# A change to a kernel

A Trainium2 kernel in raw Bass. Each change is traced through the code before it is run; then its result is given, and at the end why.

## The kernel

This version passes the check below.

~~~python
from contextlib import ExitStack
import concourse.bass as bass
from concourse import mybir
from concourse.bass import IndirectOffsetOnAxis
P = 128
QUAD = 32
NQ = P // QUAD
def slots(features):
    return -(-features // NQ)
def dlrm_tower(nc, dense_t, ids, tables, w1p, w2, small, y):
    fp32 = mybir.dt.float32
    ALU = mybir.AluOpType
    ACT = mybir.ActivationFunctionType
    F = len(tables)
    D = tables[0].shape[1]
    B = ids.shape[0]
    TILES = B // P
    DENSE = dense_t.shape[0]
    JQ = slots(F)
    H1, H2 = w2.shape
    C1, C2 = H1 // P, H2 // P
    GF = 3
    GROUPS = F // GF
    FOURS = P // NQ
    CHUNK = 8
    CHUNKS = FOURS // CHUNK
    with ExitStack() as ctx:
        def sb(name, shape, dt=fp32):
            return ctx.enter_context(nc.sbuf_tensor(name, shape, dt))
        def pb(name, shape):
            return ctx.enter_context(nc.psum_tensor(name, shape, fp32))
        def sem(name):
            return ctx.enter_context(nc.semaphore(name))
        ids_sb = sb("ids_sb", [P, TILES, F], mybir.dt.int32)
        ident = sb("ident", [P, P])
        rows = sb("rows", [P, TILES, F, D])
        emb_t = sb("emb_t", [D, 2, FOURS, NQ, QUAD])
        pairs = sb("pairs", [P, 2, JQ, P])
        w1_sb = sb("w1_sb", [P, JQ, H1])
        w2_sb = sb("w2_sb", [P, C1, H2])
        small_sb = sb("small_sb", [P, C1 + 2 * C2])
        b1_sb, b2_sb, w3_sb = small_sb[:, :C1], small_sb[:, C1:C1 + C2], small_sb[:, C1 + C2:]
        h1 = sb("h1", [P, C1, P])
        h2 = sb("h2", [P, C2, P])
        y_sb = sb("y_sb", [1, B])
        rows_t_ps = [pb(f"rows_t_ps{k}", [P, 512]) for k in range(2)]
        gram_ps = [pb(f"gram_ps{k}", [P, CHUNK, P]) for k in range(2)]
        h1_ps = pb("h1_ps", [P, C1, P])
        h2_ps = pb("h2_ps", [P, 512])
        y_ps = h2_ps[0:1, C2 * P:(C2 + 1) * P]
        ids_in = sem("ids_in")
        dense_in = sem("dense_in")
        w1_in = sem("w1_in")
        w2_in = sem("w2_in")
        small_in = sem("small_in")
        ident_clear = sem("ident_clear")
        ident_ready = sem("ident_ready")
        gathered = [[sem(f"gathered_{t}_{g}") for g in range(GROUPS)] for t in range(TILES)]
        padded = sem("padded")
        rows_transposed = sem("rows_transposed")
        emb_t_ready = sem("emb_t_ready")
        gram_done = sem("gram_done")
        pairs_by_dve = sem("pairs_by_dve")
        pairs_by_act = sem("pairs_by_act")
        h1_done = sem("h1_done")
        h1_ready = sem("h1_ready")
        h2_done = sem("h2_done")
        h2_ready = sem("h2_ready")
        y_done = sem("y_done")
        y_ready = sem("y_ready")
        y_out = sem("y_out")
        DVE_MOVES = [(q, r) for q in (0, 1) for r in range(NQ)]
        ACT_MOVES = [(q, r) for q in (2, 3) for r in range(NQ)]
        def move_pairs(t, c, q, r):
            first = 1 if r == 0 else 0
            n = (F - 1 - r) // NQ + 1 - first
            j0 = r + NQ * first
            grams = gram_ps[(t * CHUNKS + c) % 2]
            src = grams[QUAD * q:QUAD * (q + 1), :, QUAD * q + j0:QUAD * q + j0 + NQ * (n - 1) + 1:NQ]
            s0 = QUAD * q + CHUNK * c
            dst = pairs[QUAD * r:QUAD * (r + 1), t % 2, first:first + n, s0:s0 + CHUNK]
            return dst, src.rearrange("p s j -> p j s")
        block = ctx.enter_context(nc.Block())
        @block.sync
        def _(sp):
            sp.dma_start(ids_sb[:], ids.rearrange("(t p) f -> p t f", p=P)).then_inc(ids_in, 16)
            sp.dma_start(small_sb[:], small).then_inc(small_in, 16)
            sp.dma_start(w1_sb[:], w1p.rearrange("s p n -> p s n")).then_inc(w1_in, 16)
            sp.dma_start(w2_sb[:], w2.rearrange("(c p) n -> p c n", p=P)).then_inc(w2_in, 16)
            sp.wait_ge(padded, 1)
            for t in range(TILES):
                if t >= 2:
                    sp.wait_ge(h1_done, t - 1)
                    sp.wait_ge(dense_in, 16 * t)
                sp.dma_start(pairs[0:DENSE, t % 2, 0, :], dense_t[:, t * P:(t + 1) * P]).then_inc(dense_in, 16)
            sp.wait_ge(y_ready, TILES)
            sp.dma_start(y, y_sb[:]).then_inc(y_out, 16)
            sp.wait_ge(y_out, 16)
        @block.gpsimd
        def _(pool):
            nc.gpsimd.memset(ident[:], 0.0).then_inc(ident_clear, 1)
            pool.wait_ge(ident_clear, 1)
            nc.gpsimd.affine_select(out=ident[:], in_=ident[:], compare_op=ALU.not_equal, fill=1.0, base=0,
                                    pattern=[[-1, P]], channel_multiplier=1).then_inc(ident_ready, 1)
            pool.wait_ge(ids_in, 16)
            for t in range(TILES):
                for f in range(F):
                    nc.gpsimd.indirect_dma_start(
                        rows[:, t, f, :], None, tables[f],
                        IndirectOffsetOnAxis(ap=ids_sb[:, t, f:f + 1], axis=0),
                    ).then_inc(gathered[t][f // GF], 16)
        @block.tensor
        def _(pe):
            for t in range(TILES):
                for g in range(GROUPS):
                    n = t * GROUPS + g
                    pe.wait_ge(gathered[t][g], 16 * GF)
                    if n == 0:
                        pe.wait_ge(ident_ready, 1)
                    if n >= 2:
                        pe.wait_ge(emb_t_ready, n - 1)
                    for k in range(GF):
                        last = nc.tensor.transpose(rows_t_ps[n % 2][:, k * P:(k + 1) * P],
                                                   rows[:, t, g * GF + k, :], ident[:])
                    last.then_inc(rows_transposed, 1)
                pe.wait_ge(emb_t_ready, GROUPS * (t + 1))
                if t == 0:
                    pe.wait_ge(padded, 1)
                for c in range(CHUNKS):
                    n = t * CHUNKS + c
                    if n >= 2:
                        pe.wait_ge(pairs_by_dve, n - 1)
                        pe.wait_ge(pairs_by_act, n - 1)
                    for s in range(CHUNK):
                        four = emb_t[:, t % 2, c * CHUNK + s, :, :]
                        last = nc.tensor.matmul(gram_ps[n % 2][:, s, :], four.rearrange("d q f -> d (q f)"),
                                                four.rearrange("d q f -> d (q f)"), start=True, stop=True)
                    last.then_inc(gram_done, 1)
                pe.wait_ge(pairs_by_dve, CHUNKS * (t + 1))
                pe.wait_ge(pairs_by_act, CHUNKS * (t + 1))
                pe.wait_ge(dense_in, 16 * (t + 1) if t >= 2 else 32)
                if t == 0:
                    pe.wait_ge(w1_in, 16)
                else:
                    pe.wait_ge(h1_ready, t)
                for c in range(C1):
                    for s in range(JQ):
                        last = nc.tensor.matmul(h1_ps[:, c, :], w1_sb[:, s, c * P:(c + 1) * P],
                                                pairs[:, t % 2, s, :], start=(s == 0), stop=(s == JQ - 1))
                last.then_inc(h1_done, 1)
                pe.wait_ge(h1_ready, t + 1)
                if t == 0:
                    pe.wait_ge(w2_in, 16)
                    pe.wait_ge(small_in, 16)
                else:
                    pe.wait_ge(y_ready, t)
                for c in range(C2):
                    for k in range(C1):
                        last = nc.tensor.matmul(h2_ps[:, c * P:(c + 1) * P], w2_sb[:, k, c * P:(c + 1) * P],
                                                h1[:, k, :], start=(k == 0), stop=(k == C1 - 1))
                last.then_inc(h2_done, 1)
                pe.wait_ge(h2_ready, t + 1)
                for k in range(C2):
                    last = nc.tensor.matmul(y_ps, w3_sb[:, k:k + 1], h2[:, k, :],
                                            start=(k == 0), stop=(k == C2 - 1))
                last.then_inc(y_done, 1)
        @block.vector
        def _(dve):
            nc.vector.memset(emb_t[:, :, :, :, F:QUAD], 0.0)
            nc.vector.memset(pairs[:, :, 0, :], 0.0)
            nc.vector.memset(pairs[:, :, JQ - 1, :], 0.0).then_inc(padded, 1)
            dve.wait_ge(padded, 1)
            for t in range(TILES):
                if t >= 2:
                    dve.wait_ge(gram_done, CHUNKS * (t - 1))
                for g in range(GROUPS):
                    n = t * GROUPS + g
                    dve.wait_ge(rows_transposed, n + 1)
                    dst = emb_t[:, t % 2, :, :, g * GF:(g + 1) * GF].rearrange("d s q f -> d f q s")
                    src = rows_t_ps[n % 2][:, 0:GF * P].rearrange("d (f q s) -> d f q s", f=GF, q=NQ)
                    nc.vector.tensor_copy(dst, src).then_inc(emb_t_ready, 1)
                if t >= 2:
                    dve.wait_ge(h1_done, t - 1)
                for c in range(CHUNKS):
                    dve.wait_ge(gram_done, t * CHUNKS + c + 1)
                    for q, r in DVE_MOVES:
                        dst, src = move_pairs(t, c, q, r)
                        last = nc.vector.tensor_copy(dst, src)
                    last.then_inc(pairs_by_dve, 1)
        @block.scalar
        def _(act):
            act.wait_ge(padded, 1)
            act.wait_ge(small_in, 16)
            for t in range(TILES):
                if t >= 2:
                    act.wait_ge(h1_done, t - 1)
                for c in range(CHUNKS):
                    act.wait_ge(gram_done, t * CHUNKS + c + 1)
                    for q, r in ACT_MOVES:
                        dst, src = move_pairs(t, c, q, r)
                        last = nc.scalar.copy(dst, src)
                    last.then_inc(pairs_by_act, 1)
                act.wait_ge(h1_done, t + 1)
                if t >= 1:
                    act.wait_ge(h2_done, t)
                for c in range(C1):
                    last = nc.scalar.activation(h1[:, c, :], h1_ps[:, c, :], ACT.Relu, bias=b1_sb[:, c:c + 1])
                last.then_inc(h1_ready, 1)
                act.wait_ge(h2_done, t + 1)
                if t >= 1:
                    act.wait_ge(y_done, t)
                for c in range(C2):
                    last = nc.scalar.activation(h2[:, c, :], h2_ps[:, c * P:(c + 1) * P], ACT.Relu,
                                                bias=b2_sb[:, c:c + 1])
                last.then_inc(h2_ready, 1)
                act.wait_ge(y_done, t + 1)
                nc.scalar.copy(y_sb[:, t * P:(t + 1) * P], y_ps).then_inc(y_ready, 1)
def kernel(**inputs):
    import numpy as np
    import concourse.bacc as bacc
    from concourse.bass_utils import run_bass_kernel_spmd
    F = inputs["ids"].shape[1]
    w1 = np.asarray(inputs["W_top1"])
    w1p = np.zeros((slots(F), NQ, QUAD, w1.shape[1]), w1.dtype)
    i, j = np.triu_indices(F, k=1)
    w1p[j // NQ, j % NQ, i] = w1[:len(i)]
    w1p[0, 0, :w1.shape[0] - len(i)] = w1[len(i):]
    laid = {"dense_t": np.ascontiguousarray(np.asarray(inputs["dense_ctx"]).T),
            "ids": np.ascontiguousarray(inputs["ids"]),
            **{f"tbl_{f}": np.ascontiguousarray(inputs[f"tbl_{f}"]) for f in range(F)},
            "w1p": w1p.reshape(slots(F), P, -1),
            "w2": np.ascontiguousarray(inputs["W_top2"]),
            "small": np.concatenate([np.asarray(inputs[k]).reshape(-1, P)
                                     for k in ("b_top1", "b_top2", "W_top3")]).T.copy()}
    nc = bacc.Bacc("TRN2", target_bir_lowering=False, num_devices=1)
    ap = {k: nc.dram_tensor(k + "_dram", v.shape, mybir.dt.from_np(v.dtype), kind="ExternalInput").ap()
          for k, v in laid.items()}
    B = laid["ids"].shape[0]
    y = nc.dram_tensor("y_dram", (1, B), mybir.dt.float32, kind="ExternalOutput").ap()
    dlrm_tower(nc, ap["dense_t"], ap["ids"], [ap[f"tbl_{f}"] for f in range(F)], ap["w1p"], ap["w2"],
               ap["small"], y)
    r = run_bass_kernel_spmd(nc, [{k + "_dram": v for k, v in laid.items()}], core_ids=[0])
    return r.results[0]["y_dram"].reshape(B, 1)
~~~

## The check

Each version is built for the chip and then run in the instruction-level simulator with its race detector on. The run must end, and the outputs must be finite and agree with the reference within bounds. A version can fail by a data race, a semaphore race, a deadlock, NaN or inf, wrong values, a read of memory that it has not written, or a refusal by the build. The simulator fills memory that was never written with NaN and refuses most reads of bytes that still belong to an earlier tile.

## Change 1, to the kernel above

~~~diff
--- before.py
+++ after.py
@@ -5,13 +5,22 @@
 P = 128
 QUAD = 32
 NQ = P // QUAD
+HOT_ROWS = 1000
+HOT_MAX = 8
+HOT_PARTS = 125
+def feature_order(table_rows):
+    hot = [f for f, v in enumerate(table_rows) if v == HOT_ROWS][:HOT_MAX]
+    return hot + [f for f in range(len(table_rows)) if f not in hot], len(hot)
 def slots(features):
     return -(-features // NQ)
-def dlrm_tower(nc, dense_t, ids, tables, w1p, w2, small, y):
+def dlrm_tower(nc, dense_t, ids, hot_ids, tables, w1p, w2, small, y):
     fp32 = mybir.dt.float32
+    fp32r = mybir.dt.float32r
+    i32 = mybir.dt.int32
     ALU = mybir.AluOpType
     ACT = mybir.ActivationFunctionType
     F = len(tables)
+    ORDER, HOT = feature_order([tb.shape[0] for tb in tables])
     D = tables[0].shape[1]
     B = ids.shape[0]
     TILES = B // P
@@ -19,11 +28,21 @@
     JQ = slots(F)
     H1, H2 = w2.shape
     C1, C2 = H1 // P, H2 // P
-    GF = 3
-    GROUPS = F // GF
-    FOURS = P // NQ
-    CHUNK = 8
-    CHUNKS = FOURS // CHUNK
+    HC = HOT_ROWS // HOT_PARTS
+    GROUPS = [list(range(a, min(a + 4, F))) for a in range(HOT, F, 4)]
+    NG = len(GROUPS)
+    SETS = P // NQ
+    WHOLE = [dict(j0=1, j1=F, sets=8, stride=P)]
+    CUT = 20
+    SPLIT = [dict(j0=1, j1=CUT, sets=8, stride=P), dict(j0=CUT, j1=F, sets=16, stride=QUAD)]
+    def parts(t):
+        return SPLIT if t == TILES - 1 else WHOLE
+    def chunks(t, part):
+        n = sum(SETS // x["sets"] for u in range(t) for x in parts(u))
+        n += sum(SETS // x["sets"] for x in parts(t)[:parts(t).index(part)])
+        return [(n + k, k * part["sets"]) for k in range(SETS // part["sets"])]
+    def chunks_before(t):
+        return sum(SETS // x["sets"] for u in range(t) for x in parts(u))
     with ExitStack() as ctx:
         def sb(name, shape, dt=fp32):
             return ctx.enter_context(nc.sbuf_tensor(name, shape, dt))
@@ -31,10 +50,18 @@
             return ctx.enter_context(nc.psum_tensor(name, shape, fp32))
         def sem(name):
             return ctx.enter_context(nc.semaphore(name))
-        ids_sb = sb("ids_sb", [P, TILES, F], mybir.dt.int32)
+        ids_sb = sb("ids_sb", [P, TILES, F], i32)
         ident = sb("ident", [P, P])
-        rows = sb("rows", [P, TILES, F, D])
-        emb_t = sb("emb_t", [D, 2, FOURS, NQ, QUAD])
+        hot_row_i = sb("hot_row_i", [P, HC], i32)
+        hot_row = sb("hot_row", [P, HC])
+        hot_ids_sb = sb("hot_ids_sb", [HOT_PARTS, HOT, B], i32)
+        table = sb("table", [HOT_PARTS, 2, HC, D])
+        table_hi = sb("table_hi", [HOT_PARTS, 2, HC, D], fp32r)
+        table_lo = sb("table_lo", [HOT_PARTS, 2, HC, D], fp32r)
+        RING = 8
+        onehot = sb("onehot", [HOT_PARTS, RING, B], fp32r)
+        rows = sb("rows", [P, TILES, F - HOT, D])
+        emb_t = sb("emb_t", [D, TILES, SETS, NQ, QUAD])
         pairs = sb("pairs", [P, 2, JQ, P])
         w1_sb = sb("w1_sb", [P, JQ, H1])
         w2_sb = sb("w2_sb", [P, C1, H2])
@@ -44,21 +71,30 @@
         h2 = sb("h2", [P, C2, P])
         y_sb = sb("y_sb", [1, B])
         rows_t_ps = [pb(f"rows_t_ps{k}", [P, 512]) for k in range(2)]
-        gram_ps = [pb(f"gram_ps{k}", [P, CHUNK, P]) for k in range(2)]
+        gram_ps = [pb(f"gram_ps{k}", [P, 1024]) for k in range(2)]
         h1_ps = pb("h1_ps", [P, C1, P])
         h2_ps = pb("h2_ps", [P, 512])
         y_ps = h2_ps[0:1, C2 * P:(C2 + 1) * P]
         ids_in = sem("ids_in")
+        hot_ids_in = [sem(f"hot_ids_in{k}") for k in range(2)]
+        table_in = [sem(f"table_in{k}") for k in range(2)]
         dense_in = sem("dense_in")
         w1_in = sem("w1_in")
         w2_in = sem("w2_in")
         small_in = sem("small_in")
         ident_clear = sem("ident_clear")
         ident_ready = sem("ident_ready")
-        gathered = [[sem(f"gathered_{t}_{g}") for g in range(GROUPS)] for t in range(TILES)]
+        hot_row_made = sem("hot_row_made")
+        hot_row_ready = sem("hot_row_ready")
+        table_hi_ready = sem("table_hi_ready")
+        table_lo_ready = sem("table_lo_ready")
+        onehot_ready = sem("onehot_ready")
+        onehot_used = sem("onehot_used")
+        hot_moved = sem("hot_moved")
+        gathered = [[sem(f"gathered_{t}_{g}") for g in range(NG)] for t in range(TILES)]
         padded = sem("padded")
         rows_transposed = sem("rows_transposed")
-        emb_t_ready = sem("emb_t_ready")
+        rows_moved = sem("rows_moved")
         gram_done = sem("gram_done")
         pairs_by_dve = sem("pairs_by_dve")
         pairs_by_act = sem("pairs_by_act")
@@ -69,84 +105,142 @@
         y_done = sem("y_done")
         y_ready = sem("y_ready")
         y_out = sem("y_out")
-        DVE_MOVES = [(q, r) for q in (0, 1) for r in range(NQ)]
-        ACT_MOVES = [(q, r) for q in (2, 3) for r in range(NQ)]
-        def move_pairs(t, c, q, r):
-            first = 1 if r == 0 else 0
-            n = (F - 1 - r) // NQ + 1 - first
-            j0 = r + NQ * first
-            grams = gram_ps[(t * CHUNKS + c) % 2]
-            src = grams[QUAD * q:QUAD * (q + 1), :, QUAD * q + j0:QUAD * q + j0 + NQ * (n - 1) + 1:NQ]
-            s0 = QUAD * q + CHUNK * c
-            dst = pairs[QUAD * r:QUAD * (r + 1), t % 2, first:first + n, s0:s0 + CHUNK]
-            return dst, src.rearrange("p s j -> p j s")
+        HOT_LAG = HOT - NG
+        def move_pairs(engine_copy, t, part, n, s0, quadrants):
+            nj = part["j1"] - part["j0"]
+            grams = gram_ps[n % 2][:, 0:part["sets"] * part["stride"]].rearrange("p (s x) -> p s x",
+                                                                                  x=part["stride"])
+            for q in quadrants:
+                for r in range(NQ):
+                    first = part["j0"] + (r - part["j0"]) % NQ
+                    count = len(range(first, part["j1"], NQ))
+                    x0 = q * nj + first - part["j0"]
+                    src = grams[QUAD * q:QUAD * (q + 1), :, x0:x0 + NQ * (count - 1) + 1:NQ]
+                    a = QUAD * q + s0
+                    dst = pairs[QUAD * r:QUAD * (r + 1), t % 2, first // NQ:first // NQ + count,
+                                a:a + part["sets"]]
+                    last = engine_copy(dst, src.rearrange("p s j -> p j s"))
+            return last
+        DVE_QUADRANTS, ACT_QUADRANTS = (0, 1), (2, 3)
+        def move_rows(engine_copy, t, g):
+            places = GROUPS[g]
+            k = len(places)
+            n = t * NG + g
+            dst = emb_t[:, t, :, :, places[0]:places[0] + k].rearrange("d s q f -> d f q s")
+            src = rows_t_ps[n % 2][:, 0:k * P].rearrange("d (f q s) -> d f q s", f=k, q=NQ)
+            engine_copy(dst, src).then_inc(rows_moved, 1)
         block = ctx.enter_context(nc.Block())
         @block.sync
         def _(sp):
             sp.dma_start(ids_sb[:], ids.rearrange("(t p) f -> p t f", p=P)).then_inc(ids_in, 16)
+            def load_table(h):
+                if h >= 2:
+                    sp.wait_ge(table_hi_ready, h - 1)
+                    sp.wait_ge(table_lo_ready, h - 1)
+                sp.dma_start(table[:, h % 2], tables[ORDER[h]].rearrange("(p c) d -> p c d", c=HC)
+                             ).then_inc(table_in[h % 2], 16)
+            load_table(0)
+            sp.dma_start(hot_ids_sb[:, 0, :], hot_ids[0:1, :].to_broadcast([HOT_PARTS, B])
+                         ).then_inc(hot_ids_in[0], 16)
+            sp.dma_start(hot_ids_sb[:, 1:, :].rearrange("p h b -> p (h b)"),
+                         hot_ids[1:, :].rearrange("(o h) b -> o (h b)", o=1).to_broadcast(
+                             [HOT_PARTS, (HOT - 1) * B])).then_inc(hot_ids_in[1], 16)
+            load_table(1)
             sp.dma_start(small_sb[:], small).then_inc(small_in, 16)
+            sp.wait_ge(padded, 1)
+            for t in range(2):
+                sp.dma_start(pairs[0:DENSE, t, 0, :], dense_t[:, t * P:(t + 1) * P]).then_inc(dense_in, 16)
+            for h in range(2, HOT):
+                load_table(h)
             sp.dma_start(w1_sb[:], w1p.rearrange("s p n -> p s n")).then_inc(w1_in, 16)
             sp.dma_start(w2_sb[:], w2.rearrange("(c p) n -> p c n", p=P)).then_inc(w2_in, 16)
-            sp.wait_ge(padded, 1)
-            for t in range(TILES):
-                if t >= 2:
-                    sp.wait_ge(h1_done, t - 1)
-                    sp.wait_ge(dense_in, 16 * t)
+            for t in range(2, TILES):
+                sp.wait_ge(h1_done, t - 1)
+                sp.wait_ge(dense_in, 16 * t)
                 sp.dma_start(pairs[0:DENSE, t % 2, 0, :], dense_t[:, t * P:(t + 1) * P]).then_inc(dense_in, 16)
             sp.wait_ge(y_ready, TILES)
             sp.dma_start(y, y_sb[:]).then_inc(y_out, 16)
             sp.wait_ge(y_out, 16)
         @block.gpsimd
         def _(pool):
+            nc.gpsimd.iota(hot_row_i[:], pattern=[[1, HC]], base=0, channel_multiplier=HC
+                           ).then_inc(hot_row_made, 1)
             nc.gpsimd.memset(ident[:], 0.0).then_inc(ident_clear, 1)
             pool.wait_ge(ident_clear, 1)
             nc.gpsimd.affine_select(out=ident[:], in_=ident[:], compare_op=ALU.not_equal, fill=1.0, base=0,
                                     pattern=[[-1, P]], channel_multiplier=1).then_inc(ident_ready, 1)
             pool.wait_ge(ids_in, 16)
             for t in range(TILES):
-                for f in range(F):
-                    nc.gpsimd.indirect_dma_start(
-                        rows[:, t, f, :], None, tables[f],
-                        IndirectOffsetOnAxis(ap=ids_sb[:, t, f:f + 1], axis=0),
-                    ).then_inc(gathered[t][f // GF], 16)
+                for g in range(NG):
+                    for place in GROUPS[g]:
+                        f = ORDER[place]
+                        nc.gpsimd.indirect_dma_start(
+                            rows[:, t, place - HOT, :], None, tables[f],
+                            IndirectOffsetOnAxis(ap=ids_sb[:, t, f:f + 1], axis=0),
+                        ).then_inc(gathered[t][g], 16)
         @block.tensor
         def _(pe):
+            def transpose_rows(t, g):
+                n = t * NG + g
+                pe.wait_ge(gathered[t][g], 16 * len(GROUPS[g]))
+                if n >= 2:
+                    pe.wait_ge(rows_moved, n - 1)
+                for k, place in enumerate(GROUPS[g]):
+                    last = nc.tensor.transpose(rows_t_ps[n % 2][:, k * P:(k + 1) * P],
+                                               rows[:, t, place - HOT, :], ident[:])
+                last.then_inc(rows_transposed, 1)
+            pe.wait_ge(ident_ready, 1)
+            for h in range(HOT):
+                pe.wait_ge(table_lo_ready, h + 1)
+                if h >= 2:
+                    pe.wait_ge(hot_moved, h - 1)
+                for c in range(HC):
+                    n = h * HC + c
+                    pe.wait_ge(onehot_ready, n + 1)
+                    for part in (table_hi, table_lo):
+                        last = nc.tensor.matmul(gram_ps[h % 2][:, 0:B], part[:, h % 2, c, :], onehot[:, n % RING, :],
+                                                start=(c == 0 and part is table_hi),
+                                                stop=(c == HC - 1 and part is table_lo))
+                    last.then_inc(onehot_used, 1)
+                if h >= HOT_LAG:
+                    transpose_rows(0, h - HOT_LAG)
+            pe.wait_ge(hot_moved, HOT)
+            pe.wait_ge(padded, 1)
             for t in range(TILES):
-                for g in range(GROUPS):
-                    n = t * GROUPS + g
-                    pe.wait_ge(gathered[t][g], 16 * GF)
-                    if n == 0:
-                        pe.wait_ge(ident_ready, 1)
-                    if n >= 2:
-                        pe.wait_ge(emb_t_ready, n - 1)
-                    for k in range(GF):
-                        last = nc.tensor.transpose(rows_t_ps[n % 2][:, k * P:(k + 1) * P],
-                                                   rows[:, t, g * GF + k, :], ident[:])
-                    last.then_inc(rows_transposed, 1)
-                pe.wait_ge(emb_t_ready, GROUPS * (t + 1))
-                if t == 0:
-                    pe.wait_ge(padded, 1)
-                for c in range(CHUNKS):
-                    n = t * CHUNKS + c
-                    if n >= 2:
-                        pe.wait_ge(pairs_by_dve, n - 1)
-                        pe.wait_ge(pairs_by_act, n - 1)
-                    for s in range(CHUNK):
-                        four = emb_t[:, t % 2, c * CHUNK + s, :, :]
-                        last = nc.tensor.matmul(gram_ps[n % 2][:, s, :], four.rearrange("d q f -> d (q f)"),
-                                                four.rearrange("d q f -> d (q f)"), start=True, stop=True)
-                    last.then_inc(gram_done, 1)
-                pe.wait_ge(pairs_by_dve, CHUNKS * (t + 1))
-                pe.wait_ge(pairs_by_act, CHUNKS * (t + 1))
-                pe.wait_ge(dense_in, 16 * (t + 1) if t >= 2 else 32)
-                if t == 0:
-                    pe.wait_ge(w1_in, 16)
-                else:
-                    pe.wait_ge(h1_ready, t)
-                for c in range(C1):
-                    for s in range(JQ):
-                        last = nc.tensor.matmul(h1_ps[:, c, :], w1_sb[:, s, c * P:(c + 1) * P],
-                                                pairs[:, t % 2, s, :], start=(s == 0), stop=(s == JQ - 1))
+                if t >= 1:
+                    for g in range(NG):
+                        if GROUPS[g][0] < parts(t)[0]["j1"]:
+                            transpose_rows(t, g)
+                for part in parts(t):
+                    late = [g for g in range(NG) if part["j0"] <= GROUPS[g][0] and part is not parts(t)[0]]
+                    for g in late:
+                        transpose_rows(t, g)
+                    pe.wait_ge(rows_moved, t * NG + sum(g[0] < part["j1"] for g in GROUPS))
+                    nj = part["j1"] - part["j0"]
+                    for n, s0 in chunks(t, part):
+                        if n >= 2:
+                            pe.wait_ge(pairs_by_dve, n - 1)
+                            pe.wait_ge(pairs_by_act, n - 1)
+                        for s in range(part["sets"]):
+                            four = emb_t[:, t, s0 + s, :, :]
+                            a = s * part["stride"]
+                            last = nc.tensor.matmul(gram_ps[n % 2][:, a:a + NQ * nj],
+                                                    four.rearrange("d q f -> d (q f)"),
+                                                    four[:, :, part["j0"]:part["j1"]], start=True, stop=True)
+                        last.then_inc(gram_done, 1)
+                    pe.wait_ge(pairs_by_dve, chunks(t, part)[-1][0] + 1)
+                    pe.wait_ge(pairs_by_act, chunks(t, part)[-1][0] + 1)
+                    if part is parts(t)[0]:
+                        pe.wait_ge(dense_in, 16 * max(t + 1, 2))
+                        if t == 0:
+                            pe.wait_ge(w1_in, 16)
+                        else:
+                            pe.wait_ge(h1_ready, t)
+                    for c in range(C1):
+                        for s in range(part["j0"] // NQ, slots(part["j1"])):
+                            last = nc.tensor.matmul(h1_ps[:, c, :], w1_sb[:, s, c * P:(c + 1) * P],
+                                                    pairs[:, t % 2, s, :], start=(s == 0 and c == 0),
+                                                    stop=(s == JQ - 1), skip_group_check=True)
                 last.then_inc(h1_done, 1)
                 pe.wait_ge(h1_ready, t + 1)
                 if t == 0:
@@ -166,40 +260,75 @@
                 last.then_inc(y_done, 1)
         @block.vector
         def _(dve):
-            nc.vector.memset(emb_t[:, :, :, :, F:QUAD], 0.0)
-            nc.vector.memset(pairs[:, :, 0, :], 0.0)
-            nc.vector.memset(pairs[:, :, JQ - 1, :], 0.0).then_inc(padded, 1)
-            dve.wait_ge(padded, 1)
+            dve.wait_ge(hot_row_made, 1)
+            nc.vector.tensor_copy(hot_row[:], hot_row_i[:]).then_inc(hot_row_ready, 1)
+            dve.wait_ge(hot_row_ready, 1)
+            for h in range(HOT):
+                dve.wait_ge(hot_ids_in[min(h, 1)], 16)
+                for c in range(HC):
+                    n = h * HC + c
+                    if n >= RING:
+                        dve.wait_ge(onehot_used, n - RING + 1)
+                    nc.vector.tensor_scalar(onehot[:, n % RING, :], hot_ids_sb[:, h, :],
+                                            hot_row[0:HOT_PARTS, c:c + 1], None, ALU.is_equal
+                                            ).then_inc(onehot_ready, 1)
+                    if c == 0:
+                        dve.wait_ge(table_hi_ready, h + 1)
+                        nc.vector.tensor_tensor(table_lo[:, h % 2], table[:, h % 2],
+                                                table_hi[:, h % 2].bitcast(fp32), ALU.subtract
+                                                ).then_inc(table_lo_ready, 1)
+                if h == 0:
+                    nc.vector.memset(emb_t[:, :, :, :, F:QUAD].rearrange("d t s q f -> d (t s q) f"), 0.0)
+                    nc.vector.memset(emb_t[:, TILES - 1, :, :, CUT:F], 0.0)
+                    nc.vector.memset(pairs[:, :, 0, :], 0.0)
+                    nc.vector.memset(pairs[:, :, JQ - 1, :], 0.0).then_inc(padded, 1)
+                    dve.wait_ge(padded, 1)
             for t in range(TILES):
                 if t >= 2:
-                    dve.wait_ge(gram_done, CHUNKS * (t - 1))
-                for g in range(GROUPS):
-                    n = t * GROUPS + g
-                    dve.wait_ge(rows_transposed, n + 1)
-                    dst = emb_t[:, t % 2, :, :, g * GF:(g + 1) * GF].rearrange("d s q f -> d f q s")
-                    src = rows_t_ps[n % 2][:, 0:GF * P].rearrange("d (f q s) -> d f q s", f=GF, q=NQ)
-                    nc.vector.tensor_copy(dst, src).then_inc(emb_t_ready, 1)
-                if t >= 2:
                     dve.wait_ge(h1_done, t - 1)
-                for c in range(CHUNKS):
-                    dve.wait_ge(gram_done, t * CHUNKS + c + 1)
-                    for q, r in DVE_MOVES:
-                        dst, src = move_pairs(t, c, q, r)
-                        last = nc.vector.tensor_copy(dst, src)
-                    last.then_inc(pairs_by_dve, 1)
+                for part in parts(t):
+                    if t >= 1:
+                        for g in range(NG):
+                            lo = 0 if part is parts(t)[0] else part["j0"]
+                            if lo <= GROUPS[g][0] < part["j1"]:
+                                dve.wait_ge(rows_transposed, t * NG + g + 1)
+                                move_rows(nc.vector.tensor_copy, t, g)
+                    for n, s0 in chunks(t, part):
+                        dve.wait_ge(gram_done, n + 1)
+                        move_pairs(nc.vector.tensor_copy, t, part, n, s0, DVE_QUADRANTS
+                                   ).then_inc(pairs_by_dve, 1)
         @block.scalar
         def _(act):
-            act.wait_ge(padded, 1)
+            for h in range(HOT):
+                act.wait_ge(table_in[h % 2], 16 * (h // 2 + 1))
+                if h >= 2:
+                    act.wait_ge(onehot_used, HC * (h - 1))
+                nc.scalar.copy(table_hi[:, h % 2], table[:, h % 2]).then_inc(table_hi_ready, 1)
+                if h == 0:
+                    act.wait_ge(padded, 1)
+                if h >= 1:
+                    act_move_hot = h - 1
+                    act.wait_ge(onehot_used, HC * h)
+                    nc.scalar.copy(emb_t[:, :, :, :, act_move_hot].rearrange("d t s q -> d t q s"),
+                                   gram_ps[act_move_hot % 2][:, 0:B].rearrange("d (t q s) -> d t q s", t=TILES, q=NQ)
+                                   ).then_inc(hot_moved, 1)
+                    if act_move_hot >= HOT_LAG:
+                        act.wait_ge(rows_transposed, act_move_hot - HOT_LAG + 1)
+                        move_rows(nc.scalar.copy, 0, act_move_hot - HOT_LAG)
+            act.wait_ge(onehot_used, HC * HOT)
+            nc.scalar.copy(emb_t[:, :, :, :, HOT - 1].rearrange("d t s q -> d t q s"),
+                           gram_ps[(HOT - 1) % 2][:, 0:B].rearrange("d (t q s) -> d t q s", t=TILES, q=NQ)
+                           ).then_inc(hot_moved, 1)
+            act.wait_ge(rows_transposed, NG)
+            move_rows(nc.scalar.copy, 0, NG - 1)
             act.wait_ge(small_in, 16)
             for t in range(TILES):
                 if t >= 2:
                     act.wait_ge(h1_done, t - 1)
-                for c in range(CHUNKS):
-                    act.wait_ge(gram_done, t * CHUNKS + c + 1)
-                    for q, r in ACT_MOVES:
-                        dst, src = move_pairs(t, c, q, r)
-                        last = nc.scalar.copy(dst, src)
-                    last.then_inc(pairs_by_act, 1)
+                for part in parts(t):
+                    for n, s0 in chunks(t, part):
+                        act.wait_ge(gram_done, n + 1)
+                        move_pairs(nc.scalar.copy, t, part, n, s0, ACT_QUADRANTS).then_inc(pairs_by_act, 1)
                 act.wait_ge(h1_done, t + 1)
                 if t >= 1:
                     act.wait_ge(h2_done, t)
@@ -220,13 +349,18 @@
     import concourse.bacc as bacc
     from concourse.bass_utils import run_bass_kernel_spmd
     F = inputs["ids"].shape[1]
+    order, hot = feature_order([inputs[f"tbl_{f}"].shape[0] for f in range(F)])
     w1 = np.asarray(inputs["W_top1"])
     w1p = np.zeros((slots(F), NQ, QUAD, w1.shape[1]), w1.dtype)
+    pair_row = np.zeros((F, F), int)
     i, j = np.triu_indices(F, k=1)
-    w1p[j // NQ, j % NQ, i] = w1[:len(i)]
+    pair_row[i, j] = pair_row[j, i] = np.arange(len(i))
+    w1p[j // NQ, j % NQ, i] = w1[pair_row[np.asarray(order)[i], np.asarray(order)[j]]]
     w1p[0, 0, :w1.shape[0] - len(i)] = w1[len(i):]
+    ids = np.asarray(inputs["ids"])
     laid = {"dense_t": np.ascontiguousarray(np.asarray(inputs["dense_ctx"]).T),
-            "ids": np.ascontiguousarray(inputs["ids"]),
+            "ids": np.ascontiguousarray(ids),
+            "hot_ids": np.ascontiguousarray(ids.T[order[:hot]]),
             **{f"tbl_{f}": np.ascontiguousarray(inputs[f"tbl_{f}"]) for f in range(F)},
             "w1p": w1p.reshape(slots(F), P, -1),
             "w2": np.ascontiguousarray(inputs["W_top2"]),
@@ -237,7 +371,7 @@
           for k, v in laid.items()}
     B = laid["ids"].shape[0]
     y = nc.dram_tensor("y_dram", (1, B), mybir.dt.float32, kind="ExternalOutput").ap()
-    dlrm_tower(nc, ap["dense_t"], ap["ids"], [ap[f"tbl_{f}"] for f in range(F)], ap["w1p"], ap["w2"],
-               ap["small"], y)
+    dlrm_tower(nc, ap["dense_t"], ap["ids"], ap["hot_ids"], [ap[f"tbl_{f}"] for f in range(F)], ap["w1p"],
+               ap["w2"], ap["small"], y)
     r = run_bass_kernel_spmd(nc, [{k + "_dram": v for k, v in laid.items()}], core_ids=[0])
     return r.results[0]["y_dram"].reshape(B, 1)
~~~

### Trace

1. Hunks, in order.
- `feature_order` and constants: up to 8 tables of 1000 rows are put first.
- Geometry: `GROUPS` of 4 from `HOT`; `WHOLE`/`SPLIT` give columns, sets and stride in `gram_ps`; `chunks` gives a global chunk number.
- Buffers: `hot_row*`, `hot_ids_sb`, `table*`, `onehot` ring of 8; `rows` shrinks; `emb_t` gets one slot per tile; `gram_ps` becomes flat 1024 columns.
- Semaphores: new hot-path ones; `emb_t_ready` becomes `rows_moved`.
- Helpers `move_pairs`, `move_rows`.
- SP: table, id and dense loads, reordered. Pool: iota, gathers for cold tables only.
- PE: one-hot matmuls, interleaved transposes, split last tile, `h1_ps` start flag.
- DVE, ACT: one-hot making, hi/lo split, moves. Host: permuted `w1p`, `hot_ids`.

2. Shapes. The sizes are arguments and not printed. The old `gathered[t][f // GF]` needs F divisible by 3, and `CUT` lies on a group edge for HOT = 8, so F = 27, D = 128, B = 512 (TILES = 4) serve as the worked case. Groups are 8-11, 12-15, 16-19, 20-23, 24-26; NG = 5, HOT_LAG = 3. Had there been fewer hot tables the lag would change; the input is not shown.

3. Space. `hot_ids_sb` 16384, three tables 24576, `onehot` 16384, `rows` 38912, `emb_t` 65536, `pairs` 7168, `w1_sb` 14336 at H1 = 512, the rest about 10 KiB: near 189 KiB, against about 208 KiB usable. PSUM: 2 + 4 + 1 + 1 = 8 banks, as before. Fits in the worked case.

4. Hot selection. Iota gives `8*p + c`; the table load `"(p c) d -> p c d"` puts row 8p+c at the same place; 125*8 = 1000. `is_equal` with an fp32 scalar per partition gives exactly one 1 per id, and values below 1000 are exact in fp32. The DVE waits `hot_row_made`, then `hot_row_ready`, before using the scalar, which the Trainium skill's VectorE page requires even on one engine. hi + lo restores the table nearly to fp32. The output is [128, B] in the first bank of `gram_ps[h % 2]`; start only at c = 0 on `table_hi`. Operands start at partition 0 and span 125 partitions. Values are right.

5. Does a ring or table slot get overwritten early? `onehot` slot n % 8 waits `onehot_used, n - RING + 1`: at n = 8 it waits 1, at n = 63 it waits 56, exactly the matmuls of the former occupant. `table_hi` at h waits `onehot_used` 8(h-1), so the PE finished h-2; the PE had waited `table_lo_ready, h-1`, so the DVE had read that `table_hi` too. `table_lo` follows the DVE's own ring waits up to 8h-7, which covers h-2. SP reloads `table` after hi and lo of h-2. `table_in[h % 2]` serves h and h+2, but the second DMA is issued only after hi of the first, which waited for all 16. The two id loads have a semaphore each. Closed.

6. Does the hot loop deadlock? h = 0: ACT makes hi 0, then waits `padded`; the DVE makes one-hots 0..7 and lo 0, then the memsets, then `padded`. SP's `padded` wait sits after tables 0 and 1 were issued. h = 1: the DVE waits `onehot_used` 1, for which the PE needs `ident_ready`, lo 1 and one-hot 1. h = 2: the PE waits `hot_moved` 1, given by ACT in its trip 1, after `onehot_used` 8. The PE after h = 3 transposes group 0; h = 5 transposes group 2 and waits `rows_moved` 1, given by ACT in its trip 4 (`act_move_hot` 3, group 0). ACT's trip 7 moves group 3, transposed at PE h = 6. After the loop ACT moves hot 7 and group 4, transposed at PE h = 7. No cycle appears: ACT makes hi h before waiting on the PE's trip h-1.

7. `rows_moved` has two incrementing engines. ACT gives 1..5. The DVE's first move at t = 1 waits `rows_transposed` 6, and the PE waits `rows_moved` 5 at t = 0 before that transpose reaches the DVE. So no wait can be met by a different mix. At the last tile, t = 3: part 0 transposes groups 0-2 (n = 15..17), waits 18; part 1 transposes n = 18 (waits 17) and n = 19 (waits 18), then waits 20. The DVE moves groups 3, 4 in part 1 with `rows_transposed` 19, 20. All counts meet.

8. Does part 0 of the last tile read unwritten `emb_t`? Its stationary operand is all 128 (q f). Places 20..26 come from the memset of `CUT:F`, places 27..31 from `F:QUAD`, hot places from `hot_moved`, 8..19 from moves. The PE waits `padded`. Does the DVE then overwrite 20..26 while part 0's matmuls read? It reaches part 1 only after `gram_done, n + 1` for every part 0 chunk, so those matmuls are over. Zeros at i >= 20 meet zero rows of `w1p` because i < j < 20. Closed.

9. Columns. WHOLE: nj = 26, 104 of each 128 columns, four sets per bank, no crossing. `x0 = q*26 + first - 1`, with first = 4 for r = 0 and r otherwise, and last column q*26 + 25: only written columns are read. SPLIT part 1: nj = 7, 28 of 32 columns, 16 sets in one bank; first = 20 + r, slot 5; counts 2, 2, 2, 1. Slot 6 row r = 3 keeps the `JQ - 1` memset. Disjoint columns with start each, nothing accumulates across matmuls, so clearing bits is harmless. The moving operand `four[:, :, j0:j1]` is a partition plus two free dims against a flat output of equal count; the builder's handling of the unequal rank is not printed.

10. `chunks`: tiles 0-2 take n = 0..11, last tile 12..15 then 16, 17. The PE waits `n - 1` on both pair counters before rewriting `gram_ps[n % 2]`; n = 0, 1 follow `hot_moved, HOT`, so ACT has emptied the hot results. DVE on quadrants 0, 1 and ACT on 2, 3 share banks but not quadrants, which the Trainium skill's PSUM page says may run together.

11. The `h1_ps` flag: `start=(s == 0 and c == 0)`. Does c = 1 add onto the previous tile? The PSUM page states that `first_mm` clears bits over the whole bank and written quadrants, and a clear bit means overwrite. PSUM's eight banks leave `h1_ps` one, so C1 <= 4; c = 1..3 at s = 0 overwrite, later s add. In the last tile part 1 runs s = 5, 6 with no start and adds, which is the reason for the single start. `h1_ready, t` keeps ACT's read of the prior tile ahead of the clear. Correct.

12. `pairs` reuse: DVE and ACT wait `h1_done, t - 1` for t >= 2, and SP does too. Part 1 writes slots 5, 6, and part 0's matmuls on the PE read slots 0..4: disjoint. Dense waits 32 at t = 0, 1, then 48, 64, with SP gated by `dense_in, 16 * t`. `w1_in` comes after the tables; the PE waits for it at t = 0.

13. Legality. The hot copy into `emb_t` is d t q s, three free dims; the big memset is merged to two free dims. Pool touches SBUF only. `table_lo`'s two inputs start at partition 0. fp32r operands are written as fp32r by ACT and DVE. The permuted `w1p` uses a symmetric `pair_row`, matching the order of places.

14. Forecast: no fault found. The riskiest new access is the late overwrite of `emb_t[..., CUT:F]`, closed by the DVE's `dve.wait_ge(gram_done, n + 1)`; next is the shared start, closed by the one-bank `h1_ps`. What remains is unseen sizes and builder rules.

Verdict before the run: it passes the check (chance of passing: 82 in 100).

### Result

The version passed the check.

## Why change 1 passed

A near version read memory that it had not written, or went out of bounds:

~~~text
RuntimeError: Attempt to read data for sbuf tensor emb_t (id: 16) accessed memory that's partially uninitialized
~~~

From that version to this one:

~~~diff
--- before.py
+++ after.py
@@ -280,4 +280,5 @@
                 if h == 0:
                     nc.vector.memset(emb_t[:, :, :, :, F:QUAD].rearrange("d t s q f -> d (t s q) f"), 0.0)
+                    nc.vector.memset(emb_t[:, TILES - 1, :, :, CUT:F], 0.0)
                     nc.vector.memset(pairs[:, :, 0, :], 0.0)
                     nc.vector.memset(pairs[:, :, JQ - 1, :], 0.0).then_inc(padded, 1)
~~~

The place most likely to break is the first part of the last tile. `SPLIT` starts its gram matmuls when only the groups starting below `CUT = 20` have been moved: the wait is `pe.wait_ge(rows_moved, t * NG + sum(g[0] < part["j1"] for g in GROUPS))`. The moving operand is cut to `four[:, :, part["j0"]:part["j1"]]`, but the stationary operand, `four.rearrange("d q f -> d (q f)")`, still covers all 32 places. Places from `CUT` up to F belong to groups transposed later.

The added line `nc.vector.memset(emb_t[:, TILES - 1, :, :, CUT:F], 0.0)` writes them first; the PE waits for `padded` before the tile loop. The near version differs only in this line, and its message says a read of `emb_t` was "partially uninitialized". The message names no instruction, but that matmul is likely the reader. The rule is the checker's: memory must be written before such a matmul reads it.

The zeros do not alter the result: products with those places land in rows i >= 20 of columns j < 20, where `w1p` is zero because only i < j is filled. The real rows come later: the DVE moves them only after `dve.wait_ge(gram_done, n + 1)` for every chunk of the first part.

The trace in hindsight. The forecast was right. Step 8 decided it: it asked whether the first part reads unwritten places, and closed that with the `CUT:F` memset and the `padded` wait, the very line the near version lacked. The last step ranked the later overwrite of those places above their first write, yet step 8 had covered both.

Steps 2, 3, 7 and 9 rest on F = 27, D = 128 and B = 512, chosen rather than printed; step 11 rests on the size of `h1_ps`. The result settles the doubt left open in step 9, the unequal ranks of the matmul operand and output: the build accepted them. The simulator's pass leaves chip behaviour not run.

To carry over. When a change starts a matmul on part of its data, check the full extent of both operands, since the uncut one may still read places whose writes come later. Zero weights downstream make such places harmless only once they hold finite values.
